# A change to a kernel

A Trainium2 kernel in Tile for eight cores. Each change is traced through the code before it is run; then its result is given, and at the end why.

## The inputs

From the reference program:

~~~python
kernel_name = 'mk_decoder_postln_d1_seqx_r4_de9041'
~~~

The reference program's inputs, by name, type and shape, before any split over the cores:

~~~text
x: bfloat16 [64, 128, 256]
ctx_1024: bfloat16 [64, 128, 256]
L0_attn_Wq: bfloat16 [256, 1024]
L0_attn_bq: bfloat16 [1024]
L0_attn_Wk: bfloat16 [256, 1024]
L0_attn_Wv: bfloat16 [256, 1024]
L0_attn_Wproj: bfloat16 [1024, 256]
L0_attn_bproj: bfloat16 [256]
L0_attn_Wr: bfloat16 [256, 160]
L0_attn_br: bfloat16 [160]
L0_attn_b_nd: bfloat16 [10, 256]
L0_xattn_Wq: bfloat16 [256, 256]
L0_xattn_Wk: bfloat16 [256, 256]
L0_xattn_Wv: bfloat16 [256, 256]
L0_xattn_Wo: bfloat16 [256, 256]
L0_ffn_w_gate: bfloat16 [8, 256]
L0_ffn_w_fc: bfloat16 [8, 128, 256]
L0_ffn_w_proj: bfloat16 [8, 256, 128]
~~~

## The kernel

This version passes the check below.

~~~python
from types import SimpleNamespace as NS
import numpy as np
from concourse import bass, mybir
from concourse.bass_isa import ReduceOp
from concourse.libnrt import (
    PhysicalAddress,
    get_dma_mask_from_physical,
    logical_to_physical_core_id,
)
BF = mybir.dt.bfloat16
F32 = mybir.dt.float32
I32 = mybir.dt.int32
U32 = mybir.dt.uint32
ALU = mybir.AluOpType
ACTF = mybir.ActivationFunctionType
AX = mybir.AxisListType
NB = 8
CHUNKS = ((0, 2), (2, 2), (4, 2), (6, 1), (7, 1))
UNITS = ((0, 2), (2, 2), (4, 2), (6, 2))
SCHED = """
br/0/ rr.0/0/ br/1/ rr.0/2/ rr.0/1/ qp.0.2/0/ rr.0/3/ qp.0.3/0/ qp.0.2/1/ kp.0.2/0/ qp.0.3/1/ kp.0.3/0/
kp.0.2/1/s kp.0.7/0/ kp.0.3/1/v qp.0.4/0/ kp.0.7/1/s kp.0.5/0/ qp.0.4/1/ qp.0.5/0/ kp.0.5/1/s kp.0.0/0/
qp.0.5/1/ kp.0.1/0/ kp.0.0/1/v mr.0/0/ qp.0.0/0/ kp.0.1/1/v qp.1.4/0/ qp.0.0/1/ qp.0.1/0/ qp.1.4/1/ kp.0.6/0/
qp.0.1/1/ v.3.0/0/ kp.0.6/1/s qp.0.7/0/ v.3.0/1/v kp.1.6/0/ qp.0.7/1/ rr.1/0/ kp.1.6/1/v rr.1/2/ v.0.0/0/
rr.1/1/ v.1.1/0/ v.0.0/1/s rr.1/3/ v.0.1/0/ v.1.1/1/v qp.0.6/0/ v.0.1/1/v lr.1.0/0/ qp.0.6/1/ kp.0.4/0/
lr.0.0/0/ kp.0.4/1/s l1.0.0/0/ l1.1.0/0/ l1.0.0/1/ v2.1/0/ qp.1.5/0/ v2.1/1/v l1.1.0/1/ v.1.0/0/ l1.0.0/2/
lr.2.1/0/ v.1.0/1/v qp.1.5/1/ qp.1.1/0/ l1.1.0/2/ v.3.1/0/ qp.1.1/1/ a1.0.0/0/ rs.6/0/ a1.0.0/1/ v.3.1/1/s
lr.1.1/0/ a1.0.0/2/ rs.3/0/ l1.1.1/0/ l1.2.1/0/ rs.0/0/ l1.1.1/1/ v.2.0/0/ rs.1/0/ kp.1.3/0/ v.2.0/1/v l1.2.1/1/
l1.1.1/2/ qp.1.0/0/ kp.1.3/1/v lr.0.1/0/ qp.1.0/1/ l1.2.1/2/ a1.1.0/0/ a1.1.0/1/ a1.1.1/0/ a1.1.1/1/ a1.1.0/2/
lr.3.0/0/ rs.5/0/ l1.0.1/0/ a1.1.1/2/ l1.3.0/0/ rs.2/0/ l1.0.1/1/ k2.0.0/0/ rs.7/0/ qp.1.7/0/ k2.0.0/1/v
l1.3.0/1/ l1.0.1/2/ qp.1.3/0/ kp.1.2/0/ qp.1.7/1/ l1.3.0/2/ t1.1/0/ qp.1.3/1/ t1.1/2/ lr.2.0/0/ kp.1.2/1/s
t1.1/3/v rs.4/0/ a1.0.1/0/ t1.1/1/ a1.0.1/1/ lr.3.1/0/ a1.0.1/2/ j1.1/0/ t1.0/0/ j1.1/1/ t1.0/2/ t1.0/1/
l1.2.0/0/ l1.3.1/0/ t1.0/3/s j1.1/2/ a1.3.0/0/ a1.3.0/1/ l1.2.0/1/ kp.1.1/0/ j1.1/3/ a1.3.0/2/ j1.0/0/ l1.3.1/1/
l1.2.0/2/ j1.1/4/ kp.1.0/0/ kp.1.1/1/s j1.0/1/ l1.3.1/2/ v.6.0/0/ kp.1.0/1/s qp.1.2/0/ j1.0/2/ v.6.0/1/v j1.0/3/
v.4.0/0/ qp.1.2/1/ k2.0.1/0/ j1.0/4/ v.4.0/1/v v.2.1/0/ k2.0.1/1/s a1.2.0/0/ a1.2.0/1/ v.2.1/1/s x1.0/0/
lr.6.0/0/ a1.2.0/2/ x1.0/1/s v2.0/0/ q2.0/0/ v2.0/1/v qp.1.6/0/ q2.0/1/ a1.3.1/0/ a1.3.1/1/ l1.6.0/0/ qp.1.6/1/
a1.3.1/2/ l2.0.0/0/ l1.6.0/1/ x1.1/0/ v.5.0/0/ x1.1/1/v t1.3/0/ l2.0.0/1/ v.5.0/1/v t1.3/2/ l1.6.0/2/ v2.3/0/
lr.4.0/0/ t1.3/3/v t1.3/1/ l2.0.0/2/ q2.1/0/ v2.3/1/s l2.0.1/0/ q2.1/1/ l1.4.0/0/ a1.2.1/0/ l2.0.1/1/ a1.2.1/1/
j1.3/0/ a1.2.1/2/ l1.4.0/1/ l2.0.1/2/ kp.1.5/0/ j1.3/1/ kp.1.4/0/ kp.1.5/1/s l1.4.0/2/ t1.2/0/ j1.3/2/ t1.2/2/
kp.1.4/1/v t1.2/1/ l2.1.1/0/ j1.3/3/ l2.1.0/0/ t1.2/3/s a1.6.0/0/ a1.6.0/1/ j1.3/4/ a2.0/0/ l2.1.1/1/ a1.6.0/2/
j1.2/0/ l2.1.0/1/ a2.0/1/ l2.1.1/2/ v.4.1/0/ j1.2/1/ t2.0/0/ kp.1.7/0/ v.4.1/1/s l2.1.0/2/ t2.0/1/v a1.4.0/0/
j1.2/2/ a1.4.0/1/ lr.4.1/0/ kp.1.7/1/v j1.2/3/ sf/0/ lr.5.1/0/ a1.4.0/2/ l1.4.1/0/ j1.2/4/ l1.5.1/0/ l1.4.1/1/
x1.3/0/ sf/1/ a2.1/0/ x1.3/1/v j2.0/0/ l1.5.1/1/ a2.1/1/ q2.3/0/ l1.4.1/2/ lr.5.0/0/ j2.0/1/ x1.2/0/ q2.3/1/
l1.5.0/0/ l1.5.1/2/ t2.1/0/ x1.2/1/v a1.4.1/0/ j2.0/2/ l1.5.0/1/ a1.4.1/1/ v2.2/0/ t2.1/1/v a1.4.1/2/ lr.6.1/0/
j2.0/3/ v2.2/1/s q2.2/0/ l1.5.0/2/ j2.1/0/ j2.0/4/ q2.2/1/ t1.4/0/ j2.1/1/ t1.4/2/ l1.6.1/0/ t1.4/1/ a1.5.0/0/
t1.4/3/v l1.6.1/1/ a1.5.0/1/ v.5.1/0/ j2.1/2/ fz/0/ a1.5.0/2/ j2.1/3/ v.6.1/0/ v.5.1/1/s l1.6.1/2/ l2.2.1/0/
j2.1/4/ l2.2.0/0/ v.6.1/1/v l2.2.1/1/ a1.5.1/0/ a1.5.1/1/ j1.4/0/ a1.5.1/2/ l2.2.0/1/ l2.2.1/2/ mx.0/0/ mx.0/2/
j1.4/1/ v.7.1/0/ mx.0/1/s mx.0/3/s l2.2.0/2/ t1.5/0/ v.7.1/1/v t1.5/2/ t1.5/1/ mr.0/1/ l2.3.0/0/ j1.4/2/
t1.5/3/s l2.3.1/0/ mr.0/2/ j1.4/3/ a1.6.1/0/ l2.3.0/1/ a1.6.1/1/ j1.5/0/ j1.4/4/ a1.6.1/2/ mr.0/3/ l2.3.1/1/
l2.3.0/2/ fc.0.2/0/ mr.0/4/ lr.7.1/0/ fc.0.2/1/ l2.3.1/2/ fc.0.0/0/ j1.5/1/ lr.7.0/0/ mg.0/0/ j1.5/2/ a2.3/0/
mr.1/0/ fc.0.0/1/ mg.0/1/v t1.6/0/ j1.5/3/ a2.3/1/ t1.6/2/ mg.0/2/ t1.6/1/ a2.2/0/ j1.5/4/ fc.0.1/0/ t1.6/3/s
a2.2/1/ t2.3/0/ fc.0.3/0/ fc.0.1/1/ t2.3/1/v j2.3/0/ fc.0.3/1/ t2.2/0/ l1.7.1/0/ j2.3/1/ t2.2/1/s x1.5/0/
mg.0/3/ l1.7.1/1/ x1.4/0/ j2.2/0/ x1.5/1/v j1.6/0/ j2.3/2/ x1.4/1/v j2.3/3/ j2.2/1/ k2.1.0/0/ j2.3/4/ q2.5/0/
j2.2/2/ k2.1.0/1/s k2.1.1/0/ j1.6/1/ l1.7.1/2/ q2.5/1/ l1.7.0/0/ k2.1.1/1/v v2.5/0/ l1.7.0/1/ j2.2/3/ v.7.0/0/
j1.6/2/ j2.2/4/ l2.5.1/0/ j1.6/3/ v2.5/1/s hg.0.0/0/ yr.0/0/ v.7.0/1/s hg.0.3/0/ l1.7.0/2/ mx.1/0/ mx.1/2/
j1.6/4/ l2.5.1/1/ y.0.0/0/ mx.1/3/v hg.0.2/0/ q2.4/0/ a1.7.0/0/ hg.0.1/0/ mx.1/1/s a1.7.0/1/ l2.5.0/0/ l2.5.1/2/
q2.4/1/ a1.7.0/2/ mr.1/1/ y.0.1/0/ l2.5.0/1/ mr.1/2/ a1.7.1/0/ a1.7.1/1/ y.0.2/0/ a1.7.1/2/ v2.4/0/ l2.5.0/2/
mr.1/3/ l2.4.1/0/ v2.4/1/s y.0.3/0/ mr.1/4/ l2.4.1/1/ x1.6/0/ t1.7/0/ t1.7/2/ x1.6/1/s mo.0/0/ l2.4.1/2/
l2.4.0/0/ t1.7/1/ a2.5/0/ l2.4.0/1/ q2.6/0/ t1.7/3/v mo.0/1/ v2.6/0/ a2.5/1/ j1.7/0/ q2.6/1/ l2.4.0/2/ mo.0/2/
v2.6/1/s t2.5/0/ mo.0/3/ l2.6.1/0/ j1.7/1/ a2.4/0/ t2.5/1/s
|
send 0
|
l2.6.1/1/ l2.6.0/0/ j1.7/2/ mg.1/0/ a2.4/1/ j1.7/3/ fc.1.0/0/ l2.6.0/1/ mg.1/1/v l2.6.1/2/ t2.4/0/ j1.7/4/
j2.5/0/ t2.4/1/v mg.1/2/ fc.1.0/1/ x1.7/0/ j2.5/1/ j2.4/0/ l2.6.0/2/ x1.7/1/v fc.1.2/0/ j2.5/2/ j2.4/1/ mr.2/0/
q2.7/0/ fc.1.2/1/ a2.6/0/ j2.5/3/ q2.7/1/ fc.1.1/0/ j2.4/2/ j2.5/4/ j2.4/3/ fc.1.3/0/ a2.6/1/ mg.1/3/ fc.1.1/1/
l2.7.0/0/ j2.4/4/ fc.1.3/1/ t2.6/0/ mx.2/0/ l2.7.0/1/ mx.2/2/ t2.6/1/v v2.7/0/ mx.2/1/v mx.2/3/v v2.7/1/v
mr.2/1/ j2.6/0/ mr.2/2/ l2.7.1/0/ j2.6/1/ mr.2/3/ l2.7.1/1/ yr.1/0/ l2.7.0/2/ mr.2/4/ l2.7.1/2/ hg.1.1/0/
mg.2/0/ fc.2.3/0/ hg.1.0/0/ mg.2/1/s hg.1.3/0/ mr.3/0/ mg.2/2/ a2.7/0/ j2.6/2/ fc.2.3/1/ y.1.0/0/ hg.1.2/0/
j2.6/3/ a2.7/1/ y.1.1/0/ j2.6/4/ t2.7/0/ yr.2/0/ gd/0/ fc.2.2/0/ t2.7/1/s j2.7/0/ mg.2/3/ fc.2.2/1/ y.1.2/0/
j2.7/1/ y.1.3/0/ fc.2.1/0/ j2.7/2/ mo.1/0/ gd/1/ j2.7/3/ fc.2.0/0/ fc.2.1/1/ fc.2.0/1/ j2.7/4/ mo.1/1/ gd/2/
mx.3/0/ mx.3/2/ mx.3/1/v mx.3/3/s mo.1/2/ fc.3.0/0/ hg.2.1/0/ mo.1/3/ mr.3/1/ hg.2.0/0/ fc.3.1/0/ fc.3.0/1/
|
send 1
|
mr.3/2/ y.2.0/0/ fc.3.1/1/ hg.2.2/0/ y.2.1/0/ mr.3/3/ hg.2.3/0/ y.2.2/0/ mr.3/4/ y.2.3/0/ mo.2/0/ mg.3/0/
fc.3.3/0/ mg.3/1/s hg.3.0/0/ fc.3.3/1/ fc.3.2/0/ mo.2/1/ hg.3.0/1/ hg.3.1/0/ fc.3.2/1/ yr.3/0/ mo.2/2/ y.3.0/0/
hg.3.1/1/ hg.3.2/0/ mo.2/3/ hg.3.3/0/ hg.3.2/1/
|
send 2
|
y.3.1/0/ hg.3.3/1/ y.3.2/0/ y.3.3/0/ mo.3/0/ mo.3/1/ mo.3/2/ mo.3/3/
|
send 3
|
send 4
|
flag
"""
def input_shard_spec():
    ax = ("core_a", "core_b", "hbm")
    return {"x": (ax, None, None), "ctx_1024": (ax, None, None)}
def _rank0_route(arm):
    me = arm.logical % 8
    par = arm.node_id_4 & 1
    src = logical_to_physical_core_id(arm.logical, par, trn_type="TRN2")
    assert src == arm.pa.phys, (src, arm.pa.phys)
    dst = logical_to_physical_core_id(arm.logical - me, par, trn_type="TRN2")
    return me, PhysicalAddress.from_phys(dst), get_dma_mask_from_physical(src, dst)
class K:
    def __init__(self, tc, ins, outs):
        full = lambda h: h[(slice(None),) * len(h.shape)]
        self.tc, self.nc = tc, tc.nc
        self.ins = {k: full(v) for k, v in ins.items()}
        self.out = full(outs[0])
        self.alt = 0
    def evac(self, out, in_, eng):
        nc = self.nc
        if eng == "s":
            nc.scalar.copy(out=out, in_=in_)
        else:
            nc.vector.tensor_copy(out, in_)
    def mm(self, out, lhsT, rhs, start, stop):
        self.nc.tensor.matmul(out, lhsT=lhsT, rhs=rhs, start=start, stop=stop, skip_group_check=True)
    def ps(self, shape, dt=F32):
        return self.psmm.tile(shape, dt, name="mm", tag="mm")
    def tr4(self, dst, srcs, eng="v"):
        c = NS()
        def pe():
            blocks = srcs()
            c.p = self.ps([128, len(blocks), 128], BF)
            for i, s in enumerate(blocks):
                self.nc.tensor.transpose(c.p[:, i, :], s, self.ident[:])
        return [pe, lambda e=eng: self.evac(dst(), c.p[:], e)]
    def go(self, chunks):
        for f in chunks:
            f()
    def setup(self):
        nc, ins, C = self.nc, self.ins, self.const
        x, ctx = ins["x"], ins["ctx_1024"]
        par = (np.arange(128) // 16) % 2
        cst = np.zeros((128, 10), np.float32)
        cst[:, 0:8] = np.arange(8)[None, :]
        cst[:, 8] = par == 0
        cst[:, 9] = par == 1
        cdr = nc.inline_tensor(cst, name="cst_tab")
        self.cst = C.tile([128, 10], F32, name="cst")
        self.xs = C.tile([128, NB, 256], BF, name="xs", tag="wD")
        wr = C.tile([128, 2, 160], BF, name="wr")
        wq = C.tile([128, 2, 1024], BF, name="wq", tag="wA")
        wk = C.tile([128, 2, 1024], BF, name="wk", tag="wB")
        wv = C.tile([128, 2, 1024], BF, name="wv", tag="wC")
        self.wproj = C.tile([128, 8, 256], BF, name="wproj")
        wg_r = C.tile([128, 256], BF, name="wg_r")
        bq_r = C.tile([128, 128], BF, name="bq_r")
        brb = C.tile([128, 160], BF, name="brb")
        bpb = C.tile([128, 256], BF, name="bpb")
        bnd = C.tile([128, 128], BF, name="bnd")
        self.mhalf = C.tile([128, 8], F32, name="mhalf")
        nc.vector.memset(self.mhalf[:], -0.5)
        warm = C.tile([128, 512], BF, name="warm", tag="wR")
        nc.vector.memset(warm[:].bitcast(F32), 0.0)
        act0 = C.tile([128, 1], F32, name="act0")
        nc.scalar.activation(act0[:], self.mhalf[:, 0:1], ACTF.Exp)
        wqv = ins["L0_attn_Wq"].rearrange("(k p) n -> p k n", p=128)
        wkv = ins["L0_attn_Wk"].rearrange("(k p) n -> p k n", p=128)
        self.xT = C.tile([128, 2, NB, 128], BF, name="xT")
        def load_xT(h):
            nc.sync.dma_start_transpose(out=self.xT[:, :, h * 4:h * 4 + 4, :].rearrange("p k b t -> p k (b t)"),
                                        in_=x[h * 4:h * 4 + 4].rearrange("b t e -> (b t) e"))
        load_xT(0)
        nc.scalar.dma_start(out=wr[:], in_=ins["L0_attn_Wr"].rearrange("(k p) n -> p k n", p=128))
        nc.scalar.dma_start(out=brb[:], in_=ins["L0_attn_br"].partition_broadcast(128))
        nc.gpsimd.dma_start(out=bnd[0:10, :], in_=ins["L0_attn_b_nd"][:, 0:128])
        nc.gpsimd.dma_start(out=bq_r[0:8, :], in_=ins["L0_attn_bq"].rearrange("(m p) -> m p", p=128))
        for h in range(2):
            cols = slice(h * 512, h * 512 + 512)
            nc.sync.dma_start(out=wq[:, :, cols], in_=wqv[:, :, cols])
            nc.sync.dma_start(out=wk[:, :, cols], in_=wkv[:, :, cols])
        self.load_xT = load_xT
        self.ident = C.tile([128, 128], BF, name="ident")
        rev = C.tile([128, 260], BF, name="rev")
        for tl, mul, base, n in ((self.ident, -1, 0, 128), (rev, 1, -127, 260)):
            nc.gpsimd.memset(tl[:], 1.0)
            nc.gpsimd.affine_select(out=tl[:], in_=tl[:], pattern=[[mul, n]], compare_op=ALU.is_equal,
                                    fill=0.0, base=base, channel_multiplier=1)
        self.iota8 = self.cst[:, 0:8]
        self.pmask = self.cst[:, 8:10]
        self.rblk = C.tile([128, 11, 12, 128], BF, name="rblk")
        nc.vector.memset(self.rblk[:, 0:3].rearrange("p a b c -> p (a b c)").bitcast(F32), 0.0)
        nc.gpsimd.memset(self.rblk[:, 3:11].rearrange("p a b c -> p (a b c)").bitcast(F32), 0.0)
        self.QT = [C.tile([128, 8, 512], BF, name=f"QT{h}") for h in range(2)]
        self.KT = [C.tile([128, 8, 512], BF, name=f"KT{h}") for h in range(2)]
        self.V = [C.tile([128, 16, 65], BF, name=f"V{b}") for b in range(NB)]
        self.K2 = [C.tile([128, 2, 512], BF, name=f"K2{h}") for h in range(2)]
        self.V2 = [C.tile([128, 16, 17], BF, name=f"V2{b}") for b in range(NB)]
        p = self.ps([128, 512])
        for i in range(7):
            self.mm(p[:], warm[:, 0:128], warm[:], True, True)
        bndS = C.tile([128, 12 * 130], BF, name="bndS")
        nc.vector.memset(bndS[:].bitcast(F32), 0.0)
        pq = self.ps([128, 128], BF)
        nc.tensor.transpose(pq[:, 0:8], bq_r[0:8, :], self.ident[0:8, 0:8])
        self.bq = C.tile([128, 8], F32, name="bq")
        nc.vector.tensor_copy(self.bq[:], pq[:, 0:8])
        pb = self.ps([128, 128], BF)
        nc.tensor.transpose(pb[:, 0:10], bnd[0:10, :], self.ident[0:10, 0:10])
        nc.vector.tensor_copy(bndS[:].rearrange("p (a b) -> p a b", b=130)[:, :, 0:10],
                              pb[:, 0:10].unsqueeze(1).to_broadcast([128, 12, 10]))
        self.bndS, self.rev, self.wr, self.brb = bndS, rev, wr, brb
        self.xwT = {n: C.tile([128, 2, 256], BF, name="xwT" + n) for n in ("k", "v", "q", "o")}
        self.cT = C.tile([128, 2, NB, 128], BF, name="cT")
        self.wfcT = C.tile([128, 2, 8, 128], BF, name="wfcT")
        self.wpjT = C.tile([128, 8, 2, 128], BF, name="wpjT")
        self.rdr = [nc.dram_tensor(f"r_dram{h}", [128, 10, 64], BF) for h in range(2)]
        for b in range(NB):
            nc.gpsimd.memset(self.V[b][:, :, 64:65], 1.0)
            nc.gpsimd.memset(self.V2[b][:, :, 16:17], 1.0)
        self.sel = C.tile([128, 8, 128], BF, name="sel")
        for e in range(8):
            nc.gpsimd.tensor_copy(self.sel[:, e, :], self.ident[:, e:e + 1].to_broadcast([128, 128]))
        self.xb = C.tile([128, NB, 256], F32, name="xb")
        self.bpb, self.cdr = bpb, cdr
        self.wq, self.wk, self.wv = wq, wk, wv
        self.wg_r = wg_r
        self.rs = C.tile([128, 2, NB, 16], F32, name="rs")
        self.rs1, self.rs2 = self.rs[:, 0], self.rs[:, 1]
        self.ones = C.tile([128, 128], BF, name="ones")
        nc.gpsimd.memset(self.ones[:], 1.0)
        self.x1 = [C.tile([128, 256], BF, name=f"x1_{b}") for b in range(NB)]
        self.x2 = [C.tile([128, 256], BF, name=f"x2_{b}") for b in range(NB)]
    def rel(self, h):
        nc, c = self.nc, NS(p={})
        def pe(b):
            p = c.p[b] = self.ps([128, 2, 160])
            for i in range(2):
                for k in range(2):
                    self.mm(p[:, i, :], self.xT[:, k, h * 4 + b + i, :], self.wr[:, k, :], i == 0 and k == 0, k == 1)
        def dv(b):
            if b == 0:
                c.r = self.const.tile([128, 10, 4, 16], BF, name="rsb", tag=f"rsb{h}")
            nc.vector.tensor_tensor(
                out=c.r[:, :, b:b + 2, :].rearrange("p n b h -> p b n h"),
                in0=c.p[b][:].rearrange("p b (h n) -> p b n h", n=10),
                in1=self.brb[:].rearrange("p (h n) -> p n h", n=10).unsqueeze(1).to_broadcast([128, 2, 10, 16]), op=ALU.add)
            if b == 2:
                nc.sync.dma_start(out=self.rdr[h][:], in_=c.r[:].rearrange("t n b h -> t n (b h)"))
                self.loads(h)
        return [lambda: pe(0), lambda: dv(0), lambda: pe(2), lambda: dv(2)]
    def loads(self, h):
        nc, ins = self.nc, self.ins
        tr = nc.sync.dma_start_transpose
        if h == 0:
            self.load_xT(1)
            nc.sync.dma_start(out=self.wv[:], in_=ins["L0_attn_Wv"].rearrange("(k p) n -> p k n", p=128))
        else:
            nc.sync.dma_start(out=self.xs[:], in_=ins["x"].rearrange("b t e -> t b e"))
            nc.sync.dma_start(out=self.cst[:], in_=self.cdr[:])
            nc.sync.dma_start(out=self.bpb[:], in_=ins["L0_attn_bproj"].partition_broadcast(128))
        for tp in range(12):
            t0, g0 = 117 - 11 * tp, 0
            if t0 < 0:
                t0, g0 = 0, -t0
            n = 11 - g0
            nc.sync.dma_start(out=self.rblk[tp * 10:tp * 10 + 10, g0:11, 11 - tp, h * 64:h * 64 + 64],
                              in_=self.rdr[h][t0:t0 + n].rearrange("g n c -> n g c"))
        if h == 0:
            tr(out=self.xwT["k"][:], in_=ins["L0_xattn_Wk"])
            tr(out=self.cT[:].rearrange("p k b t -> p k (b t)"), in_=ins["ctx_1024"].rearrange("b t e -> (b t) e"))
            tr(out=self.xwT["v"][:], in_=ins["L0_xattn_Wv"])
        else:
            for n in ("q", "o"):
                tr(out=self.xwT[n][:], in_=ins["L0_xattn_W" + n])
            nc.sync.dma_start(out=self.wproj[:], in_=ins["L0_attn_Wproj"].rearrange("(k p) n -> p k n", p=128))
            nc.sync.dma_start(out=self.wg_r[0:8, :], in_=ins["L0_ffn_w_gate"])
            tr(out=self.wfcT[:].rearrange("p k e i -> p k (e i)"), in_=ins["L0_ffn_w_fc"].rearrange("e i h -> (e i) h"))
            tr(out=self.wpjT[:].rearrange("p e k i -> p (e k i)"), in_=ins["L0_ffn_w_proj"].rearrange("e h i -> (e h) i"))
    def toep(self):
        c = NS()
        def pe():
            c.p = self.ps([128, 138])
            for tp in range(12):
                self.mm(c.p[0:120, :], self.bndS[:, tp * 120:tp * 120 + 120], self.rev[:, tp * 11:tp * 11 + 138],
                        tp == 0, tp == 11)
        def dv():
            self.brev = self.const.tile([128, 138], BF, name="brev")
            self.nc.vector.tensor_scalar(out=self.brev[0:120, :], in0=c.p[0:120, :], scalar1=8.0, scalar2=None,
                                         op0=ALU.mult)
        return [pe, dv]
    def resid(self, b):
        return [lambda: self.nc.gpsimd.tensor_tensor(out=self.xb[:, b, :], in0=self.xs[:, b, :], in1=self.bpb[:],
                                                     op=ALU.add)]
    def setup_f(self):
        c = NS()
        def pe():
            c.p = self.ps([128, 2, 128], BF)
            for k in range(2):
                self.nc.tensor.transpose(c.p[:, k, 0:8], self.wg_r[0:8, k * 128:(k + 1) * 128], self.ident[0:8, 0:8])
        def ev():
            self.wgT = self.const.tile([128, 2, 8], BF, name="wgT")
            self.nc.vector.tensor_copy(self.wgT[:], c.p[:, :, 0:8])
        return [pe, ev]
    def mm2(self, c, shape, lhsT, rhs):
        c.p = self.ps(shape)
        for k in range(2):
            self.mm(c.p[:], lhsT(k), rhs(k), k == 0, k == 1)
    def q_proj(self, hf, m):
        c = NS()
        xT = lambda k: self.xT[:, k, hf * 4:hf * 4 + 4, :].rearrange("p b t -> p (b t)")
        return [lambda: self.mm2(c, [128, 512], lambda k: self.wq[:, k, m * 128:(m + 1) * 128], xT),
                lambda: self.nc.scalar.activation(self.QT[hf][:, m, :], c.p[:], ACTF.Identity,
                                                  bias=self.bq[:, m:m + 1])]
    def k_proj(self, hf, m):
        c = NS()
        xT = lambda k: self.xT[:, k, hf * 4:hf * 4 + 4, :].rearrange("p b t -> p (b t)")
        return [lambda: self.mm2(c, [128, 512], lambda k: self.wk[:, k, m * 128:(m + 1) * 128], xT),
                lambda e="v": self.evac(self.KT[hf][:, m, :], c.p[:], e)]
    def v_proj(self, b, h):
        c = NS()
        return [lambda: self.mm2(c, [128, 512], lambda k: self.xT[:, k, b, :],
                                 lambda k: self.wv[:, k, h * 512:(h + 1) * 512]),
                lambda e="v": self.evac(self.V[b][:, h * 8:h * 8 + 8, 0:64],
                                        c.p[:].rearrange("p (h d) -> p h d", d=64), e)]
    def k2_proj(self, hf, m):
        c = NS()
        cT = lambda k: self.cT[:, k, hf * 4:hf * 4 + 4, :].rearrange("p b t -> p (b t)")
        return [lambda: self.mm2(c, [128, 512], lambda k: self.xwT["k"][:, k, m * 128:(m + 1) * 128], cT),
                lambda e="v": self.evac(self.K2[hf][:, m, :], c.p[:], e)]
    def v2_proj(self, b):
        c = NS()
        return [lambda: self.mm2(c, [128, 256], lambda k: self.cT[:, k, b, :], lambda k: self.xwT["v"][:, k, :]),
                lambda e="v": self.evac(self.V2[b][:, :, 0:16], c.p[:].rearrange("p (h d) -> p h d", d=16), e)]
    def softmax_p(self, c, scale, safe):
        nc = self.nc
        def ex():
            c.P = self.work.tile([128, 8, 128], BF, name="P", tag="P", bufs=4)
            src = c.lg[:].rearrange("p a j t -> p (a j t)")
            if not safe:
                nc.scalar.activation(c.P[:].rearrange("p s t -> p (s t)"), src, ACTF.Exp, scale=scale)
                return
            z = self.const.tile([128, 1024], F32, name="z", tag="wC")
            mx = self.const.tile([128, 1024], F32, name="mx", tag="wD")
            nc.scalar.mul(z[:], src, scale)
            nc.gpsimd.affine_select(out=z[:].rearrange("p (s t) -> p s t", t=128),
                                    in_=z[:].rearrange("p (s t) -> p s t", t=128),
                                    pattern=[[0, 8], [1, 128]], compare_op=ALU.is_ge, fill=-1.0e30,
                                    base=0, channel_multiplier=-1)
            nc.gpsimd.partition_all_reduce(mx[:], z[:], channels=128, reduce_op=ReduceOp.max)
            nc.vector.tensor_tensor(out=z[:], in0=z[:], in1=mx[:], op=ALU.subtract)
            nc.scalar.activation(c.P[:].rearrange("p s t -> p (s t)"), z[:], ACTF.Exp)
        def mask():
            nc.gpsimd.affine_select(out=c.P[:], in_=c.P[:], pattern=[[0, 8], [1, 128]], compare_op=ALU.is_ge,
                                    fill=0.0, base=0, channel_multiplier=-1)
        return [ex, mask]
    def lnorm(self, c, p, add, out):
        nc, S = self.nc, self.small
        def stat():
            c.r = self.work.tile([128, 256], F32, name="r", tag="r", bufs=3)
            c.st = S.tile([128, 6], F32, name="st", tag="st")
            nc.vector.tensor_tensor(out=c.r[:], in0=p(), in1=add(), op=ALU.add)
            nc.vector.bn_stats(c.st[:], c.r[:])
        def aggr():
            c.mv = S.tile([128, 2], F32, name="mv", tag="mv")
            c.ve = S.tile([128, 1], F32, name="ve", tag="ve")
            nc.vector.bn_aggr(c.mv[:], c.st[:])
            nc.vector.tensor_scalar(out=c.ve[:], in0=c.mv[:, 1:2], scalar1=1e-5, scalar2=None, op0=ALU.add)
        def pw():
            c.rstd = S.tile([128, 1], F32, name="rstd", tag="rstd")
            nc.gpsimd.tensor_tensor(out=c.rstd[:], in0=c.ve[:], in1=self.mhalf[:, 0:1], op=ALU.pow)
        def norm():
            nc.vector.tensor_scalar(out=out(), in0=c.r[:], scalar1=c.mv[:, 0:1], scalar2=c.rstd[:],
                                    op0=ALU.subtract, op1=ALU.mult)
        return [stat, aggr, pw, norm]
    def lr(self, b, gi):
        def pe():
            lg = self.LG[b, gi] = self.pslg.tile([128, 2, 4, 128], F32, name="lg", tag="lg")
            hsel = self.rblk[:, :, :, b * 16 + gi * 8:b * 16 + gi * 8 + 8].rearrange(
                "p g u (j a) -> p g u a j", a=2)
            lgt = lg[:].rearrange("p a j t -> p a t j")
            for g in range(11):
                u0 = 1 if g < 4 else 0
                for a in range(2):
                    t0 = 11 * u0 + g - 4
                    nu = 12 - u0
                    o = lgt[:, a, t0:t0 + 11 * (nu - 1) + 1:11, :]
                    self.mm(o, self.brev[0:120, 10 - g:138 - g], hsel[0:120, g, u0:12, a, :], g == 0, False)
        return [pe]
    def l1(self, b, gi, safe=False):
        hf, bl = b // 4, b % 4
        tk = slice(bl * 128, bl * 128 + 128)
        c = self.P1[b, gi] = NS()
        def pe():
            c.lg = self.LG.pop((b, gi))
            for j in range(4):
                m = gi * 4 + j
                for a in range(2):
                    rows = slice(a * 64, a * 64 + 64)
                    self.mm(c.lg[:, a, j, :], self.KT[hf][rows, m, tk], self.QT[hf][rows, m, tk], False, True)
        return [pe] + self.softmax_p(c, 0.125, safe)
    def av1(self, b, gi):
        nc = self.nc
        c = NS(av=[None, None])
        def pe(a2):
            P = self.P1[b, gi].P
            av = c.av[a2] = self.ps([128, 4, 65])
            for j2 in range(4):
                hl = a2 * 4 + j2
                self.mm(av[:, j2, :], P[:, (hl % 2) * 4 + hl // 2, :], self.V[b][:, gi * 8 + hl, :], True, True)
        def dv():
            if b not in self.A1:
                self.A1[b] = self.work.tile([128, 16, 64], BF, name="A", tag="A", bufs=2)
            rs = [self.rs1[:, b, gi * 8 + a2 * 4:gi * 8 + a2 * 4 + 4] for a2 in range(2)]
            for a2 in range(2):
                nc.vector.reciprocal(rs[a2], c.av[a2][:, :, 64])
            for a2 in range(2):
                h0 = gi * 8 + a2 * 4
                nc.vector.tensor_tensor(out=self.A1[b][:, h0:h0 + 4, :], in0=c.av[a2][:, :, 0:64],
                                        in1=rs[a2].unsqueeze(2).to_broadcast([128, 4, 64]), op=ALU.mult)
        return [lambda: pe(0), lambda: pe(1), dv]
    def t1(self, b):
        out = []
        for i in range(2):
            def dst(i=i):
                if b not in self.AT1:
                    self.AT1[b] = self.work.tile([128, 8, 128], BF, name="AT", tag="AT", bufs=2)
                return self.AT1[b][:, i * 4:i * 4 + 4, :]
            out += self.tr4(dst, lambda i=i: [self.A1[b][:, 2 * m:2 * m + 2, :].rearrange("p h d -> p (h d)")
                                              for m in range(i * 4, i * 4 + 4)], "sv"[i])
        return out
    def pj1(self, b):
        c = NS()
        def pe():
            AT = self.AT1.pop(b)
            c.p = self.ps([128, 256])
            for m in range(8):
                self.mm(c.p[:], AT[:, m, :], self.wproj[:, m, :], m == 0, m == 7)
        return [pe] + self.lnorm(c, lambda: c.p[:], lambda: self.xb[:, b, :], lambda: self.x1[b][:])
    def x1t(self, b):
        def dst():
            self.X1T[b] = self.work.tile([128, 2, 128], BF, name="x1T", tag="x1T", bufs=2)
            return self.X1T[b][:]
        return self.tr4(dst, lambda: [self.x1[b][:, k * 128:(k + 1) * 128] for k in range(2)], "s")
    def q2(self, b):
        nc, c = self.nc, NS()
        def pe():
            x1T = self.X1T.pop(b)
            c.p = self.ps([128, 2, 128])
            for m in range(2):
                for k in range(2):
                    self.mm(c.p[:, m, :], self.xwT["q"][:, k, m * 128:(m + 1) * 128], x1T[:, k, :],
                            m == 0 and k == 0, k == 1)
        def ev():
            qz = self.QZ[b] = self.work.tile([128, 2, 2, 128], BF, name="qz", tag="qz", bufs=2)
            for pr in range(2):
                nc.scalar.activation(qz[:, pr], c.p[:], ACTF.Copy, scale=self.pmask[:, pr:pr + 1])
        return [pe, ev]
    def l2(self, b, sg, safe=False):
        hf, bl = b // 4, b % 4
        tk = slice(bl * 128, bl * 128 + 128)
        c = self.P2[b, sg] = NS()
        def pe():
            qz = self.QZ[b]
            lg = c.lg = self.pslg.tile([128, 2, 4, 128], F32, name="lg", tag="lg")
            for m in range(2):
                for pr in range(2):
                    for a in range(2):
                        s = sg * 2 + a
                        rows = slice(s * 32, s * 32 + 32)
                        self.nc.tensor.matmul(lg[:, a, m * 2 + pr, :], lhsT=self.K2[hf][rows, m, tk],
                                              rhs=qz[rows, pr, m, :], start=True, stop=True, skip_group_check=True,
                                              tile_position=(s * 32, 0))
        return [pe] + self.softmax_p(c, 0.25, safe)
    def av2(self, b):
        nc, c = self.nc, NS()
        def pe():
            av = c.av = self.ps([128, 16, 17])
            for sg in range(2):
                P = self.P2[b, sg].P
                for a in range(2):
                    for m in range(2):
                        for pr in range(2):
                            h = m * 8 + (sg * 2 + a) * 2 + pr
                            self.mm(av[:, h, :], P[:, a * 4 + m * 2 + pr, :], self.V2[b][:, h, :], True, True)
        def dv():
            rs = self.rs2[:, b, :]
            nc.vector.reciprocal(rs, c.av[:, :, 16])
            A = self.A2[b] = self.work.tile([128, 16, 16], BF, name="A2", tag="A2", bufs=2)
            nc.vector.tensor_tensor(out=A[:], in0=c.av[:, :, 0:16], in1=rs.unsqueeze(2).to_broadcast([128, 16, 16]),
                                    op=ALU.mult)
        return [pe, dv]
    def t2(self, b):
        def dst():
            self.AT2[b] = self.work.tile([128, 2, 128], BF, name="A2T", tag="A2T", bufs=2)
            return self.AT2[b][:]
        return self.tr4(dst, lambda: [self.A2[b][:, k * 8:k * 8 + 8, :].rearrange("p h d -> p (h d)")
                                      for k in range(2)], "s")
    def pj2(self, b):
        c = NS()
        def pe():
            AT = self.AT2.pop(b)
            c.p = self.ps([128, 256])
            for k in range(2):
                self.mm(c.p[:], AT[:, k, :], self.xwT["o"][:, k, :], k == 0, k == 1)
        return [pe] + self.lnorm(c, lambda: c.p[:], lambda: self.x1[b][:], lambda: self.x2[b][:])
    def moe_x(self, u):
        b0, nb = UNITS[u]
        out = []
        for k in range(2):
            def dst(k=k):
                if u not in self.X2T:
                    self.X2T[u] = self.work.tile([128, 2, 4, 128], BF, name="x2T", tag="x2T", bufs=2)
                return self.X2T[u][:, k, 0:nb, :]
            out += self.tr4(dst, lambda k=k: [self.x2[b][:, k * 128:(k + 1) * 128] for b in range(b0, b0 + nb)],
                            "vs"[k])
        return out
    def moe_r(self, u):
        b0, nb = UNITS[u]
        nc, S, c = self.nc, self.small, NS()
        t = lambda n, shape, dt=F32: S.tile(shape, dt, name=n, tag=n + str(nb), bufs=1 if nb == 4 else 2)
        def zero():
            self.GZ[u] = self.work.tile([128, 4, 128], BF, name="gz", tag="gz", bufs=1)
            nc.gpsimd.memset(self.GZ[u][:], 0.0)
        def pe():
            x2T = self.X2T[u]
            c.p = self.ps([128, 4, 8])
            for i in range(nb):
                for k in range(2):
                    self.mm(c.p[:, i, :], x2T[:, k, i, :], self.wgT[:, k, :], i == 0 and k == 0, k == 1)
        def top():
            c.mx, c.ix, c.df = t("mx8", [128, nb, 8]), t("ix8", [128, nb, 8], U32), t("df", [128, nb])
            lgt = t("lgt", [128, nb, 8])
            nc.vector.tensor_copy(lgt[:], c.p[:, 0:nb])
            for i in range(nb):
                nc.vector.max(c.mx[:, i, :], lgt[:, i, :])
            nc.vector.tensor_tensor(out=c.df[:], in0=c.mx[:, :, 0], in1=c.mx[:, :, 1], op=ALU.subtract)
            for i in range(nb):
                nc.vector.max_index(c.ix[:, i, :], c.mx[:, i, :], lgt[:, i, :])
        def th():
            c.th = t("th", [128, nb])
            nc.scalar.activation(c.th[:], c.df[:], ACTF.Tanh, scale=0.5)
        def gate():
            gz = self.GZ[u]
            w12, ixf, ga = t("w12", [128, 2, nb]), t("ixf", [128, nb, 2]), t("ga", [128, 2, nb, 8])
            nc.vector.tensor_copy(ixf[:], c.ix[:, :, 0:2])
            io = self.iota8.unsqueeze(1).to_broadcast([128, nb, 8])
            for j in range(2):
                nc.vector.tensor_tensor(out=ga[:, j], in0=io,
                                        in1=ixf[:, :, j].unsqueeze(2).to_broadcast([128, nb, 8]), op=ALU.is_equal)
            nc.vector.tensor_scalar(out=w12[:, 0], in0=c.th[:], scalar1=0.5, scalar2=0.5, op0=ALU.mult, op1=ALU.add)
            nc.vector.tensor_scalar(out=w12[:, 1], in0=c.th[:], scalar1=-0.5, scalar2=0.5, op0=ALU.mult, op1=ALU.add)
            for j in range(2):
                nc.vector.tensor_tensor(out=ga[:, j], in0=ga[:, j],
                                        in1=w12[:, j].unsqueeze(2).to_broadcast([128, nb, 8]), op=ALU.mult)
            nc.vector.tensor_tensor(out=gz[:, 0:nb, 0:8], in0=ga[:, 0], in1=ga[:, 1], op=ALU.add)
        return [zero, pe, top, th, gate]
    def moe_g(self, u):
        nc, nb, c = self.nc, UNITS[u][1], NS()
        def dst():
            self.GT[u] = self.work.tile([128, 4, 128], BF, name="gT", tag="gT", bufs=2)
            return self.GT[u][:, 0:nb, :]
        def store():
            c.d = self.gdr[u]
            nc.scalar.dma_start(out=c.d[:], in_=self.GT[u][0:8, 0:nb, :].rearrange("p b t -> p (b t)"))
        def spread():
            self.GB[u] = self.const.tile([128, 8, nb * 128], BF, name="gB", tag=("wA", "wB")[u % 2])
            nc.scalar.dma_start(out=self.GB[u][:].rearrange("p e t -> p (e t)"),
                                in_=c.d[:].rearrange("e t -> (e t)").partition_broadcast(128))
        chunks = self.tr4(dst, lambda: [self.GZ[u][:, i, :] for i in range(nb)])
        return chunks if u == len(UNITS) - 1 else chunks + [store, spread]
    def moe_fc(self, u, s):
        nb = UNITS[u][1]
        T, ne = nb * 128, 4 // nb
        c = NS()
        def pe():
            c.p = self.ps([128, 512])
            for j in range(ne):
                for k in range(2):
                    self.mm(c.p[:, j * T:(j + 1) * T], self.wfcT[:, k, s * ne + j, :],
                            self.X2T[u][:, k, 0:nb].rearrange("p b t -> p (b t)"), j == 0 and k == 0, k == 1)
        def act():
            self.HM[u, s] = self.work.tile([128, 512], BF, name="hm", tag="hm", bufs=4)
            self.nc.scalar.activation(self.HM[u, s][:], c.p[:], ACTF.Gelu)
        return [pe, act]
    def moe_hg(self, u, s):
        nb = UNITS[u][1]
        T, ne = nb * 128, 4 // nb
        c = NS()
        def pe():
            c.p = self.ps([128, 512])
            for j in range(ne):
                self.mm(c.p[:, j * T:(j + 1) * T], self.sel[:, s * ne + j, :],
                        self.GT[u][:, 0:nb].rearrange("p b t -> p (b t)"), j == 0, True)
        def dv():
            self.HG[u, s] = self.work.tile([128, 4, 128], BF, name="hg", tag="hg", bufs=4)
            self.nc.vector.tensor_tensor(out=self.HG[u, s][:].rearrange("p b t -> p (b t)"), in0=c.p[:],
                                         in1=self.HM.pop((u, s))[:], op=ALU.mult)
        def dv_b():
            self.HG[u, s] = self.work.tile([128, 4, 128], BF, name="hg", tag="hg", bufs=4)
            self.nc.vector.tensor_tensor(out=self.HG[u, s][:].rearrange("p b t -> p (b t)"),
                                         in0=self.GB[u][:, s * ne:(s + 1) * ne, :].rearrange("p e t -> p (e t)"),
                                         in1=self.HM.pop((u, s))[:], op=ALU.mult)
        return [pe, dv] if u == len(UNITS) - 1 else [dv_b]
    def moe_yr(self, u):
        b0, nb = UNITS[u]
        def pe():
            self.Y[u] = self.pslg.tile([128, 4, 256], F32, name="y", tag="lg")
            for i in range(nb):
                self.mm(self.Y[u][:, i, :], self.ident[:], self.x2[b0 + i][:], i % 2 == 0, False)
        return [pe]
    def moe_y(self, u, s):
        nb = UNITS[u][1]
        ne = 4 // nb
        def pe():
            hg = self.HG.pop((u, s))
            for j in range(ne):
                for i in range(nb):
                    self.mm(self.Y[u][:, i, :], hg[:, j * nb + i, :],
                            self.wpjT[:, s * ne + j].rearrange("p k i -> p (k i)"), False, s * ne + j == 7)
        return [pe]
    def moe_o(self, u):
        b0, nb = UNITS[u]
        nc, S, c = self.nc, self.small, NS()
        t = lambda n, shape: S.tile(shape, F32, name=n, tag=n + str(nb), bufs=1 if nb == 4 else 2)
        def stat():
            c.mv, c.ve = t("omv", [128, nb, 2]), t("ove", [128, nb])
            st = t("ost", [128, nb, 6])
            for i in range(nb):
                nc.vector.bn_stats(st[:, i, :], self.Y[u][:, i, :])
            for i in range(nb):
                nc.vector.bn_aggr(c.mv[:, i, :], st[:, i, :])
            nc.vector.tensor_scalar(out=c.ve[:], in0=c.mv[:, :, 1], scalar1=1e-5, scalar2=None, op0=ALU.add)
        def pw():
            c.rstd = t("ors", [128, nb])
            nc.gpsimd.tensor_tensor(out=c.rstd[:], in0=c.ve[:], in1=self.mhalf[:, 0:nb], op=ALU.pow)
        def dv():
            c.nm = t("onm", [128, nb])
            nc.vector.scalar_tensor_tensor(out=c.nm[:], in0=c.mv[:, :, 0], scalar=-1.0, in1=c.rstd[:], op0=ALU.mult,
                                           op1=ALU.mult)
            for i in range(0, nb, 2):
                nc.vector.tensor_scalar(out=self.yout(b0 + i), in0=self.Y[u][:, i, :], scalar1=c.mv[:, i, 0:1],
                                        scalar2=c.rstd[:, i:i + 1], op0=ALU.subtract, op1=ALU.mult)
        def act():
            for i in range(1, nb, 2):
                nc.scalar.activation(self.yout(b0 + i), self.Y[u][:, i, :], ACTF.Identity, bias=c.nm[:, i:i + 1],
                                     scale=c.rstd[:, i:i + 1])
        return [stat, pw, dv, act]
    def yout(self, b):
        for c, (b0, nb) in enumerate(CHUNKS):
            if b0 <= b < b0 + nb:
                return self.ys[c][:, b - b0, :]
    def guard(self):
        nc, S, c = self.nc, self.small, NS()
        def cnt():
            rs = self.rs[:].rearrange("p a b h -> p (a b h)")
            g = S.tile([128, 256], F32, name="grd", tag="grd", bufs=1)
            g2 = S.tile([128, 256], F32, name="grd2", tag="grd2", bufs=1)
            cnt = S.tile([128, 1], F32, name="cnt", tag="cnt", bufs=1)
            c.cb = S.tile([128, 1], BF, name="cntb", tag="cntb", bufs=1)
            nc.vector.tensor_scalar(out=g[:], in0=rs, scalar1=1e-30, scalar2=None, op0=ALU.is_ge)
            nc.vector.scalar_tensor_tensor(out=g2[:], in0=rs, scalar=1e30, in1=g[:], op0=ALU.is_le, op1=ALU.mult,
                                           accum_out=cnt[:])
            nc.vector.tensor_copy(c.cb[:], cnt[:])
        def pe():
            c.p = self.ps([128, 1])
            self.mm(c.p[:], self.ones[:], c.cb[:], True, True)
        def fl():
            self.flag = S.tile([128, 1], F32, name="flag", tag="flag", bufs=1)
            nc.vector.tensor_copy(self.flag[:], c.p[:])
        return [cnt, pe, fl]
    def redo(self):
        for d in (self.A1, self.AT1, self.X2T):
            d.clear()
        for b in range(NB):
            for gi in range(2):
                self.go(self.lr(b, gi))
                self.go(self.l1(b, gi, True))
                self.go(self.av1(b, gi))
            for f in (self.t1, self.pj1, self.x1t, self.q2):
                self.go(f(b))
            for sg in range(2):
                self.go(self.l2(b, sg, True))
            for f in (self.av2, self.t2, self.pj2):
                self.go(f(b))
        for u in range(len(UNITS)):
            for f in (self.moe_x, self.moe_r, self.moe_g, self.moe_yr):
                self.go(f(u))
            for s in range(2 * UNITS[u][1]):
                for f in (self.moe_fc, self.moe_hg, self.moe_y):
                    self.go(f(u, s))
            self.go(self.moe_o(u))
    def run(self):
        tc, nc = self.tc, self.nc
        for n in ("LG", "P1", "A1", "AT1", "X1T", "QZ", "P2", "A2", "AT2", "HM", "HG", "X2T", "GZ", "GT", "GB", "Y"):
            setattr(self, n, {})
        ET = mybir.EngineType
        PE, ACT, DVE, POOL, SP = ET.PE, ET.Activation, ET.DVE, ET.Pool, ET.SP
        stages = dict(rr=self.rel, br=self.toep, qp=self.q_proj, kp=self.k_proj, v=self.v_proj,
                      k2=self.k2_proj, v2=self.v2_proj, sf=self.setup_f, rs=self.resid, lr=self.lr, l1=self.l1,
                      a1=self.av1, t1=self.t1, j1=self.pj1, x1=self.x1t, q2=self.q2, l2=self.l2, a2=self.av2,
                      t2=self.t2, j2=self.pj2, mx=self.moe_x, mr=self.moe_r, mg=self.moe_g, fc=self.moe_fc,
                      hg=self.moe_hg, yr=self.moe_yr, y=self.moe_y, mo=self.moe_o, gd=self.guard,
                      fz=lambda: [lambda: nc.vector.memset(flags[:], 0.0)])
        with (
            tc.sbuf_pool(name="const", bufs=1) as self.const,
            tc.sbuf_pool(name="work", bufs=2) as self.work,
            tc.sbuf_pool(name="small", bufs=4) as self.small,
            tc.psum_pool(name="pslg", bufs=2) as self.pslg,
            tc.psum_pool(name="psmm", bufs=4) as self.psmm,
        ):
            nch = len(CHUNKS)
            self.gdr = [nc.dram_tensor(f"gate_dram{u}", [8, nb * 128], BF) for u, (_, nb) in enumerate(UNITS)]
            flags = self.const.tile([128, 8, 1], F32, name="flags")
            self.every = [nc.dram_tensor(f"recv{c}", [8, nb, 128, 256], BF) for c, (_, nb) in enumerate(CHUNKS)]
            self.ys = [self.const.tile([128, nb, 256], BF, name=f"ys{c}") for c, (_, nb) in enumerate(CHUNKS)]
            outr = self.out.rearrange("(r b) t e -> r b t e", r=8)
            outv = self.out.rearrange("(r b) t e -> t r b e", r=8)
            with tc.manual_schedule(engines={PE, ACT, DVE, POOL, SP}):
                self.setup()
            built = {}
            def emit(toks):
                for tok in toks:
                    name, i, e = tok.split("/")
                    if name not in built:
                        f, *args = name.split(".")
                        built[name] = stages[f](*map(int, args))
                    f = built[name][int(i)]
                    with nc.named_scope("S_"+name.replace(".","_")+"_c"+i):
                        f(e) if e else f()
            parts = [p.split() for p in SCHED.split("|")]
            with tc.manual_schedule(engines={PE, ACT, DVE, POOL} | {SP}):
                emit(parts[0])
            with tc.collective(replica_groups=[list(range(8))], shared_outs=[e[:] for e in self.every] + [flags[:]],
                               sems=2 * nch + 1) as cc:
                def send(c, sem):
                    src, (b0, nb) = self.ys[c], CHUNKS[c]
                    cc.wait_entry_barrier(synchronizes=[self.every[c][:]])
                    for arm in tc.SwitchCoreId([POOL, SP], n=256):
                        me, dst, mask = _rank0_route(arm)
                        if me:
                            cc.remote_dma(self.every[c][me].rearrange("j p e -> p j e"),
                                          src[:], remote_sem=sem,
                                          pid=dst.pnc, routing_id=dst.rid, dma_engine_mask=mask)
                        else:
                            n = 0
                            for k in range(1, 8):
                                s = logical_to_physical_core_id(arm.logical + k, arm.node_id_4 & 1, trn_type="TRN2")
                                n += bin(get_dma_mask_from_physical(s, arm.pa.phys)).count("1")
                            cc.wait_inc(sem, n, acquire=[self.every[c][:]])
                            nc.sync.dma_start(out=outr[1:8, b0:b0 + nb], in_=self.every[c][1:8])
                    nc.sync.dma_start(out=outv[:, 0, b0:b0 + nb, :], in_=src[:])
                def flag():
                    cc.remote_dma_broadcast_einops(flags[:], self.flag[:], remote_sem=cc.sems[2 * nch],
                                                   repeat="R p f -> S p R f")
                for part in parts[1:]:
                    if part[0] == "flag":
                        flag()
                    elif part[0] == "send":
                        send(int(part[1]), cc.sems[int(part[1])])
                    else:
                        with tc.manual_schedule(engines={PE, ACT, DVE, POOL}):
                            emit(part)
                cc.wait_inc(cc.sems[2 * nch], 16, acquire=[flags[:]])
                fm = self.const.tile([128, 1], F32, name="fm")
                fi = self.const.tile([128, 1], I32, name="fi")
                nc.vector.tensor_reduce(fm[:], flags[:, :, 0], axis=AX.X, op=ALU.min)
                nc.vector.tensor_copy(fi[:], fm[:])
                v = nc.values_load(fi[0:1, 0:1], min_val=0, max_val=128 * 256)
                with tc.If(v != 128 * 256):
                    self.redo()
                    for c in range(nch):
                        send(c, cc.sems[nch + c])
def kernel(tc, ins, outs):
    K(tc, ins, outs).run()
~~~

## The check

Each version is built for the chip and then run in the instruction-level simulator with its race detector on. The run must end, and the outputs must be finite and agree with the reference within bounds. A version can fail by a data race, a semaphore race, a deadlock, NaN or inf, wrong values, a read of memory that it has not written, or a refusal by the build. The simulator fills memory that was never written with NaN and refuses most reads of bytes that still belong to an earlier tile. Tile gives a tile its slot at its first write; tiles of one tag take their slots in the order in which the code first writes them, while other ready work may be reordered; a deadlock over slots is found when the kernel is built. The race detector takes semaphore waits and drains, with what follows from them, as order. Queue order serves between TensorE's matmuls and transposes, except in the row-tile case below; on another engine it does not order a compute instruction's write after an earlier compute instruction's read, whatever the distance. It also counts as data races, when nothing orders them, two engines on one PSUM bank and 32-partition quadrant, reads included; two matmuls from different row tiles of one tiling mode into one bank and quadrant; and two Pool instructions in which different Q7 cores both read or both write the same 16 partitions, the cores being counted from each operand's start partition. A wait on an engine's compute instruction covers its earlier compute instructions. Most reads of SBUF or PSUM bytes last written under another tensor's name are refused, padding included.

## Change 1, to the kernel above

~~~diff
--- before.py
+++ after.py
@@ -700,7 +700,7 @@
             nch = len(CHUNKS)
             self.gdr = [nc.dram_tensor(f"gate_dram{u}", [8, nb * 128], BF) for u, (_, nb) in enumerate(UNITS)]
             flags = self.const.tile([128, 8, 1], F32, name="flags")
-            self.every = [nc.dram_tensor(f"recv{c}", [8, nb, 128, 256], BF) for c, (_, nb) in enumerate(CHUNKS)]
+            self.every = [nc.dram_tensor(f"recv{i}", [8, CHUNKS[i % nch][1], 128, 256], BF) for i in range(2 * nch)]
             self.ys = [self.const.tile([128, nb, 256], BF, name=f"ys{c}") for c, (_, nb) in enumerate(CHUNKS)]
             outr = self.out.rearrange("(r b) t e -> r b t e", r=8)
             outv = self.out.rearrange("(r b) t e -> t r b e", r=8)
@@ -714,20 +714,20 @@
                         f, *args = name.split(".")
                         built[name] = stages[f](*map(int, args))
                     f = built[name][int(i)]
-                    with nc.named_scope("S_"+name.replace(".","_")+"_c"+i):
-                        f(e) if e else f()
+                    f(e) if e else f()
             parts = [p.split() for p in SCHED.split("|")]
             with tc.manual_schedule(engines={PE, ACT, DVE, POOL} | {SP}):
                 emit(parts[0])
             with tc.collective(replica_groups=[list(range(8))], shared_outs=[e[:] for e in self.every] + [flags[:]],
                                sems=2 * nch + 1) as cc:
-                def send(c, sem):
+                def send(i):
+                    c, sem, every = i % nch, cc.sems[i], self.every[i]
                     src, (b0, nb) = self.ys[c], CHUNKS[c]
-                    cc.wait_entry_barrier(synchronizes=[self.every[c][:]])
+                    cc.wait_entry_barrier(synchronizes=[every[:]])
                     for arm in tc.SwitchCoreId([POOL, SP], n=256):
                         me, dst, mask = _rank0_route(arm)
                         if me:
-                            cc.remote_dma(self.every[c][me].rearrange("j p e -> p j e"),
+                            cc.remote_dma(every[me].rearrange("j p e -> p j e"),
                                           src[:], remote_sem=sem,
                                           pid=dst.pnc, routing_id=dst.rid, dma_engine_mask=mask)
                         else:
@@ -735,8 +735,8 @@
                             for k in range(1, 8):
                                 s = logical_to_physical_core_id(arm.logical + k, arm.node_id_4 & 1, trn_type="TRN2")
                                 n += bin(get_dma_mask_from_physical(s, arm.pa.phys)).count("1")
-                            cc.wait_inc(sem, n, acquire=[self.every[c][:]])
-                            nc.sync.dma_start(out=outr[1:8, b0:b0 + nb], in_=self.every[c][1:8])
+                            cc.wait_inc(sem, n, acquire=[every[:]])
+                            nc.sync.dma_start(out=outr[1:8, b0:b0 + nb], in_=every[1:8])
                     nc.sync.dma_start(out=outv[:, 0, b0:b0 + nb, :], in_=src[:])
                 def flag():
                     cc.remote_dma_broadcast_einops(flags[:], self.flag[:], remote_sem=cc.sems[2 * nch],
@@ -745,7 +745,7 @@
                     if part[0] == "flag":
                         flag()
                     elif part[0] == "send":
-                        send(int(part[1]), cc.sems[int(part[1])])
+                        send(int(part[1]))
                     else:
                         with tc.manual_schedule(engines={PE, ACT, DVE, POOL}):
                             emit(part)
@@ -755,9 +755,9 @@
                 nc.vector.tensor_reduce(fm[:], flags[:, :, 0], axis=AX.X, op=ALU.min)
                 nc.vector.tensor_copy(fi[:], fm[:])
                 v = nc.values_load(fi[0:1, 0:1], min_val=0, max_val=128 * 256)
-                with tc.If(v != 128 * 256):
+                with tc.If(v != 128 * 256 - 1):
                     self.redo()
                     for c in range(nch):
-                        send(c, cc.sems[nch + c])
+                        send(nch + c)
 def kernel(tc, ins, outs):
     K(tc, ins, outs).run()
~~~

### Trace

1. The hunks in order.
 - `self.every`: five DRAM tensors become ten, `recv0` to `recv9`, of shape `[8, CHUNKS[i % nch][1], 128, 256]`.
 - `emit`: the `named_scope` wrapper goes; the same calls remain.
 - `send(i)`: `c = i % nch`, `sem = cc.sems[i]`, `every = self.every[i]`. The barrier, remote DMA, wait and core 0's copy out use the local `every`.
 - The main sends call `send(int(part[1]))`.
 - The condition becomes `v != 128 * 256 - 1`, and the sends in the branch are `send(nch + c)`.

2. Index arithmetic. `nch` is 5 and is set before the list. For i = 0, 3, 4 the block counts are 2, 1, 1. For i = 5, 8, 9 `i % 5` is 0, 3, 4, so the counts are again 2, 1, 1. `src = self.ys[c]` has `[128, nb, 256]`, and `every[me]` rearranged to `p j e` has the same shape. `sems=2 * nch + 1` gives 11: 0-4 for main sends, 5-9 for branch sends, 10 for the flag. None is used by two sends. `shared_outs` takes all ten and `flags`. Names are distinct. This closes.

3. Removed scope: `f(e) if e else f()` runs with the same arguments in the same order, and no wait or tile goes with the block.

4. What does `v` hold? `cnt` counts entries of `rs`, 2*8*16 = 256 per partition, between 1e-30 and 1e30. 256 is exact in bf16. The ones matmul sums 128 partitions to 32768 on every partition, and the minimum over eight cores is 32768. `values_load` allows up to `128 * 256`. Previously 32768 != 32768 was false. Now 32768 != 32767 is true. So on good data all eight cores take the branch, and `redo` executes. The question becomes whether `redo` and the second sends are correct when run.

5. Are the inputs of `redo` still alive? It reads `rblk`, `brev`, `QT`, `KT`, `V`, `xb`, `wproj`, `xwT`, `K2`, `V2`, `wgT`, `wfcT`, `wpjT`, `sel`, `ident`, `cst`, `mhalf`. Each has its own name as tag. The reused tags are wA to wD and wR: `wq`, `wk`, `wv`, `xs`, `warm`. `redo` calls no projection, no `resid` and no `rel`, so none of these five is read again. `x1`, `x2` and `xb`: `pj1` rewrites `x1[b]` from `xb`, which nothing overwrote, and `pj2` rewrites `x2[b]` from the new `x1[b]`.

6. Are the stale dictionaries harmful? `A1`, `AT1` and `X2T`, which are filled only when a key is absent, are cleared. `P1`, `P2`, `QZ`, `A2`, `AT2`, `GZ`, `GT`, `GB`, `Y` are assigned anew before use; `LG`, `HM`, `HG` are popped. For b=0: `lr(0,0)` sets `LG[0,0]`, `l1` pops it and sets `P1[0,0]`, `av1` reads it. b=4 and b=7 use `hf` 1 and token slices 0 and 384. Closed.

7. Safe softmax. `z` is `[128, 1024]` F32, 4096 bytes, in tag wC whose `wv` is 2*1024*2 = 4096. `mx` is in wD against `xs` at 8*256*2 = 4096. The slots are single, and each `z` has its last read in its own Exp, so the 32 calls go in series. ScalarE writes `z` whole from PSUM; Pool touches only SBUF; VectorE subtracts operands that both start at partition 0.

8. Values. Keys lie on partitions and queries on the free axis. The select keeps t - s >= 0, with -1e30 elsewhere. The all-reduce gives the maximum over keys, finite because s = t is kept. Masked entries give exp of about -1e30, which is 0; the later `mask` writes 0 again. The shift cancels in `reciprocal` of the ones column. The scales 0.125 and 0.25 match the first path. No NaN arises.

9. PSUM under the scheduler. `lg` spans two banks, two slots make four, and `psmm` adds four: eight. In `lr`, `g == 0` starts each bank a, and later g accumulate or overwrite cleared columns. TensorE writes land in issue order, as the Trainium skill's PSUM page states. Could a later g be issued first? All operands of `lr` are long ready, and the calls stand in order g = 0 to 10 behind the same slot wait, so nothing favours a reversal. In `l1`, row half a writes only bank a; in `l2`, s = sg*2 + a writes bank a of its own tile. So two row tiles never share a bank there.

10. Other shared-bank groups. `moe_yr` puts i = 0 and 1 in one bank with start on i = 0 only. Both `x2` blocks are read by `moe_x` earlier in the code, so the code order likely stands. `moe_r` and `moe_fc` start at their first matmul; the remaining ones need at least the same transpose half. These close.

11. Slots in the branch. `P` has four; each head group's P is read by its `av` before the next four are needed. `A`, `AT`, `x1T`, `qz` and `A2` are consumed inside one b. For u, the sequence s = 0 to 3 is fc, hg, y, so `hm` and `hg` free themselves. `gz` is single and ends at the transposes of `moe_g`. No cycle appears. `gdr[u]` is stored and then spread by tracked DMAs of the same tensor.

12. Second sends: what would go wrong with one receive buffer? Core 0 may still be copying `recv0` out when a fast peer sends again, and the flag exchange waits for no such copy. With the change, peers write `every[5]` to `every[9]`, which the first round neither reads nor writes. Core 0 waits with `cc.wait_inc(sem, n, acquire=[every[:]])` on `sems[5 + c]`, which only these DMAs raise. Early arrival is harmless, since the count stays and the buffer is idle.

13. Does the second copy out race the first? `outr[1:8, b0:b0 + nb]` and `outv[:, 0, ...]` are written twice under the same names. These are `dma_start` calls outside a critical section, whose overlap is tracked. The Trainium skill's DMA page warns that queue order alone would not order them, so the semaphore wait generated from that overlap is what counts.

14. Does rewriting `ys` race with the first remote read of it? `dv` and `act` of `moe_o` write `ys[c]` after `cc.remote_dma(..., src[:], ...)` read it. `src[:]` is a named tile operand, so the write has a dependency on that read; how its local completion is signalled is not printed. The distance is long, but distance is no order. This is the residual risk, not a found fault.

15. Weighing. The altered condition forces the whole recomputation, but its inputs survive, its softmax is equivalent, and the new buffers remove the cross-core overwrite that execution of the branch would otherwise expose. The riskiest access is the second remote write; it closes with `every = self.every[i]` and its own `cc.sems[i]`. The forecast is a pass, with the `ys` rewrite as the main doubt.

Verdict before the run: it passes the check (chance of passing: 72 in 100).

### Result

The version passed the check.

## Why change 1 passed

A near version failed with a data race:

~~~text
concourse.bass_interp.WorkerRaceCondition: Worker process crashed during simulation: 1 (exit code 1)
Worker 1 raised bass_rust.RaceCondition: Multi-core race on recv0: prior op issued by core 0, current op issued by core 2 (detected on core 0)
WRITE(recv0) without proper synchronization with prior op READ(recv0) that updates DMAHW1_88 to 112, but this WRITE only waited on DMAHW1_88 >= 96. The prior op is SDMA packets on HWDGE queue of SP (qSPDynamicHW) engines 0,1,2,3,4,5,6 (#45 on engine 0).
[cut]
~~~

From that version to this one:

~~~diff
--- before.py
+++ after.py
@@ -701,5 +701,5 @@
             self.gdr = [nc.dram_tensor(f"gate_dram{u}", [8, nb * 128], BF) for u, (_, nb) in enumerate(UNITS)]
             flags = self.const.tile([128, 8, 1], F32, name="flags")
-            self.every = [nc.dram_tensor(f"recv{c}", [8, nb, 128, 256], BF) for c, (_, nb) in enumerate(CHUNKS)]
+            self.every = [nc.dram_tensor(f"recv{i}", [8, CHUNKS[i % nch][1], 128, 256], BF) for i in range(2 * nch)]
             self.ys = [self.const.tile([128, nb, 256], BF, name=f"ys{c}") for c, (_, nb) in enumerate(CHUNKS)]
             outr = self.out.rearrange("(r b) t e -> r b t e", r=8)
@@ -721,11 +721,12 @@
             with tc.collective(replica_groups=[list(range(8))], shared_outs=[e[:] for e in self.every] + [flags[:]],
                                sems=2 * nch + 1) as cc:
-                def send(c, sem):
+                def send(i):
+                    c, sem, every = i % nch, cc.sems[i], self.every[i]
                     src, (b0, nb) = self.ys[c], CHUNKS[c]
-                    cc.wait_entry_barrier(synchronizes=[self.every[c][:]])
+                    cc.wait_entry_barrier(synchronizes=[every[:]])
                     for arm in tc.SwitchCoreId([POOL, SP], n=256):
                         me, dst, mask = _rank0_route(arm)
                         if me:
-                            cc.remote_dma(self.every[c][me].rearrange("j p e -> p j e"),
+                            cc.remote_dma(every[me].rearrange("j p e -> p j e"),
                                           src[:], remote_sem=sem,
                                           pid=dst.pnc, routing_id=dst.rid, dma_engine_mask=mask)
@@ -735,6 +736,6 @@
                                 s = logical_to_physical_core_id(arm.logical + k, arm.node_id_4 & 1, trn_type="TRN2")
                                 n += bin(get_dma_mask_from_physical(s, arm.pa.phys)).count("1")
-                            cc.wait_inc(sem, n, acquire=[self.every[c][:]])
-                            nc.sync.dma_start(out=outr[1:8, b0:b0 + nb], in_=self.every[c][1:8])
+                            cc.wait_inc(sem, n, acquire=[every[:]])
+                            nc.sync.dma_start(out=outr[1:8, b0:b0 + nb], in_=every[1:8])
                     nc.sync.dma_start(out=outv[:, 0, b0:b0 + nb, :], in_=src[:])
                 def flag():
@@ -745,5 +746,5 @@
                         flag()
                     elif part[0] == "send":
-                        send(int(part[1]), cc.sems[int(part[1])])
+                        send(int(part[1]))
                     else:
                         with tc.manual_schedule(engines={PE, ACT, DVE, POOL}):
@@ -758,5 +759,5 @@
                     self.redo()
                     for c in range(nch):
-                        send(c, cc.sems[nch + c])
+                        send(nch + c)
 def kernel(tc, ins, outs):
     K(tc, ins, outs).run()
~~~

The new condition `v != 128 * 256 - 1` is true for the good total 32768, so every core runs `redo()` and calls `send` for all five chunks a second time; cores 1 to 7 push and core 0 receives. The easiest place to break is the receive buffer on core 0. Its SP copy `in_=every[1:8]` may still be reading chunk c of the first round when a faster peer pushes the second round.

No wait on the peer covers that copy. `cc.wait_inc(sem, n, acquire=[every[:]])` only makes core 0's own later accesses wait for arrivals, and the flag exchange does not wait for the copy to finish.

What keeps it right is the list of `2 * nch` buffers with `every = self.every[i]`: round two writes `recv5` to `recv9`, which round one never touches.

The near version reused `self.every[c]` in both rounds, and its message shows the result. A write of `recv0` issued by core 2 met core 0's SP-queue read, which raises DMAHW1_88 to 112, having waited only for 96. The read is the first-round copy out and the write core 2's second-round push: core 2 writes `recv0` once a round, and each copy waits for the pushes of its own round, so only the second push can follow a copy. The deciding rule, from the message, is that a remote write needs synchronization with the earlier read of the same buffer, such as a wait for that read's full count. The original kernel reused the buffers too, but `v != 128 * 256` was false on this data and the branch was skipped.

On a chip. No chip run of this version is shown, and a pass in the simulator leaves that open.

The trace in hindsight. The forecast was right. Step 12 decided it: it named core 0's pending copy of `recv0`, a fast peer and the missing order, which is the pair the near version's message reports. Step 4's count, 2*8*16 = 256 per partition and 32768 in all, recounts correctly and shows that the branch runs. Step 14's doubt, the rewrite of `ys` after the first remote read, is settled as to the detector: the branch ran and nothing was reported. Step 13's double copy into `outr` is settled likewise. Step 9 argued that nothing favours a reversal of the `lr` matmuls, and steps 13 and 14 assumed tracked dependencies; these rested on unprinted scheduler behaviour. Two steps hold a false detail. Step 5 lists wR among the reused tags, but only `warm` carries it. Step 10 says that the later matmuls of `moe_r` and `moe_fc` need the same transpose half as the first, but those with k = 1 read only the other half, so that argument for their order does not hold. Neither changes the verdict.

To carry over. When a change makes a skipped repeat of a cross-core push run, check that the receiver's reads of the first round are ordered before the peers' second writes, or that the second round has buffers of its own; the receiver's own arrival wait gives the senders no such order.
